# A change to a kernel

A Trainium2 kernel in raw Bass. Each change is traced through the code before it is run; then its result is given, and at the end why.

## The inputs

From the reference program:

~~~python
kernel_name = 'mk_gnn_resnorm_d4_gnn_r8_f0e264'
~~~

The reference program's inputs, by name, type and shape:

~~~text
x: float32 [1024, 512]
src: int32 [17408]
dst: int32 [17408]
edge_attr_32: float32 [17408, 32]
edge_attr_4: float32 [17408, 4]
edge_weight: float32 [17408]
L0_gnn_W_gcn: float32 [2, 512, 512]
L0_gnn_b_gcn: float32 [2, 512]
L0_gnn_W_mlp: float32 [2, 512, 512]
L0_gnn_b_mlp: float32 [2, 512]
L1_gnn_Ws: float32 [8, 512, 64]
L1_gnn_Wb: float32 [8, 64]
L1_gnn_a_w: float32 [8, 128]
L1_gnn_a_b: float32 [8]
L2_gnn_W_pre0: float32 [128, 128]
L2_gnn_b_pre0: float32 [128]
L2_gnn_W_pre1: float32 [128, 128]
L2_gnn_W_nd0: float32 [128, 128]
L2_gnn_b_nd0: float32 [128]
L2_gnn_W_nd1: float32 [128, 128]
L2_gnn_W_g1: float32 [256, 256]
L2_gnn_b_g1: float32 [256]
L2_gnn_W_g2: float32 [256, 256]
L2_gnn_b_g2: float32 [256]
L2_gnn_W_f1: float32 [32, 32]
L2_gnn_W_f2: float32 [32, 512]
L2_gnn_W_s1: float32 [384, 32]
L2_gnn_W_s2: float32 [32, 512]
L2_gnn_W_o0: float32 [128, 128]
L2_gnn_b_o0: float32 [128]
L2_gnn_W_o1: float32 [128, 128]
L3_gnn_wc: float32 [512, 512]
L3_gnn_wn: float32 [512, 512]
L3_gnn_bias: float32 [512]
~~~

## The kernel

This version passes the check below. Parts that the changes do not touch are left out, as marked.

~~~python
from contextlib import ExitStack
import concourse.bass as bass
from concourse import mybir
F32 = mybir.dt.float32
BF16 = mybir.dt.bfloat16
I32 = mybir.dt.int32
I16 = mybir.dt.int16
ALU = mybir.AluOpType
ACT = mybir.ActivationFunctionType
AX = mybir.AxisListType.X
P = 128
N = 1024
NB = N // P
D = 512
FB = D // P
E = 17408
TE = E // P
SUP = 256
TPS = SUP // P
S = E // SUP + NB - 1
T = S * TPS
GT = 8
KEYS = NB * NB
T2 = 200
DG = 4
WIN = 4
REC = 39
R_SH, R_W, R_I, R_J = 32, 36, 37, 38
LAYERS = 2
HEADS, DH = 8, 64
# ... lines 31 to 35 left out
def sbuf(c, name, shape, dtype=F32, stack=None):
    return (stack or c.stack).enter_context(c.nc.sbuf_tensor(name, shape, dtype))
def psum(c, name, shape, stack, dtype=F32):
    return stack.enter_context(c.nc.psum_tensor(name, shape, dtype))
def semaphore(c, name):
    got = c.semaphores.enter_context(c.nc.semaphore(name))
    c.used.append(got)
    return got
# ... lines 44 to 46 left out
        def _(sp):
            for one in c.used:
                sp.sem_clear(one)
    c.semaphores.close()
    c.used = []
def chained(engine, finished):
    count, before, mark, size = [0], [0], [0], [0]
    def chain(instruction):
        instruction.then_inc(finished, 1)
        count[0] += 1
        engine.wait_ge(finished, before[0] + count[0])
    def turn(i, per):
        before[0], mark[0], size[0] = i * per, count[0], per
    def close(turns):
        assert count[0] - mark[0] == size[0], (count[0] - mark[0], size[0])
        before[0], count[0] = 0, mark[0] + turns * size[0]
    return chain, turn, close
def constants(c):
# ... lines 65 to 69 left out
    c.before = sbuf(c, "before", [P, P])
    c.ones = sbuf(c, "ones", [P, P])
    c.iota_col = sbuf(c, "iota_col", [P, 1])
    made = semaphore(c, "constants_made")
    with nc.Block() as block:
        @block.gpsimd
        def _(pool):
            chain, _, _ = chained(pool, made)
            chain(nc.gpsimd.iota(c.iota_row[:], [[1, P]], base=0, channel_multiplier=0,
                                 allow_small_or_imprecise_dtypes=True))
            chain(nc.gpsimd.iota(c.iota_tile[:], [[1, T2]], base=0, channel_multiplier=0,
                                 allow_small_or_imprecise_dtypes=True))
            chain(nc.gpsimd.iota(c.iota_sup[:], [[1, S]], base=0, channel_multiplier=0,
                                 allow_small_or_imprecise_dtypes=True))
            chain(nc.gpsimd.iota(c.iota_col[:], [[0, 1]], base=0, channel_multiplier=1,
                                 allow_small_or_imprecise_dtypes=True))
            chain(nc.gpsimd.memset(c.ones[:], 1.0))
            chain(nc.gpsimd.memset(c.ident[:], 0.0))
            chain(nc.gpsimd.affine_select(out=c.ident[:], in_=c.ident[:], compare_op=ALU.not_equal, fill=1.0,
                                          base=0, pattern=[[-1, P]], channel_multiplier=1))
            chain(nc.gpsimd.memset(c.before[:], 0.0))
            chain(nc.gpsimd.affine_select(out=c.before[:], in_=c.before[:], compare_op=ALU.is_ge, fill=1.0,
                                          base=0, pattern=[[-1, P]], channel_multiplier=1))
def adjacency(c, j, i, n=1):
    return c.pair[:, j * NB + i:j * NB + i + n, 0, :]
def counts(c, j, i, n=1):
# ... lines 96 to 104 stand in the diff
        "weights_turned", "weights_turned_out", "weights_multiplied", "weights_out"))
    totals_ready, zero_made, ratio_ready, placed, cleared, past_ready, keys_ready, low_ready = (
        semaphore(c, n) for n in ("totals_ready", "zero_made", "ratio_ready", "edges_placed", "matrices_cleared",
                                  "tiles_past", "keys_of_tiles", "low_digits_hot"))
    spots_made, pairs_made, pairs_cleared, pairs_back, wide, bias_made, bias_out, key_step = (
        semaphore(c, n) for n in ("spots_made", "pairs_made", "pairs_cleared", "pairs_back",
                                  "biases_wide", "biases_multiplied", "biases_out", "key_step"))
    pairs_sent = c.stack.enter_context(nc.semaphore("pairs_sent"))
    sorted_pairs = nc.dram_tensor("sorted_pairs", [P * T2, 2], F32, kind="Internal").ap()
    HR = 3
    with ExitStack() as stack:
# ... lines 116 to 122 stand in the diff
        pairs_in = sb("pairs_in", [P, T2, 2])
        ahead = sb("keys_ahead", [P, T2 // WIN, WIN])
        slots_f = sb("slots_f", [P, T2 // WIN])
        code = sb("code", [P, TE])
        ratio = sb("ratio", [P, TE])
        in_key = sb("in_key", [P, KEYS, TE], BF16)
        tile_end = sb("tile_end", [P, KEYS])
        shift = sb("shift", [P, KEYS])
        high = sb("high", [P, TE])
        low = sb("low", [P, TE])
        hot_low = sb("hot_low", [P, HR, DG, P])
        hot_high = sb("hot_high", [P, HR, DG, 2, T2])
        zero = zeros[:].bitcast(BF16)[:, 0:2 * T2]
        one = sb("one", [P, 1])
        own_end = sb("own_end", [KEYS, KEYS])
        end_of_key = sb("end_of_key", [KEYS, 1])
        past = sb("past", [KEYS, T2])
        counts_ps = psum(c, "counts_ps", [P, 2, KEYS], stack)
        keys_ps = psum(c, "keys_ps", [P, T2], stack)
        perm_ps = psum(c, "perm_ps", [P, 2 * T2], stack)
        w_ps = [psum(c, f"w_ps{f}", [P, D], stack) for f in range(FB)]
        scratch = c.pair[:, 0:KEYS, :, :].rearrange("p k n i -> p (k n i)")
        upto = scratch[:, 0:KEYS * TE].rearrange("p (k t) -> p k t", t=TE)
        w_t = scratch[:, KEYS * TE:KEYS * TE + LAYERS * FB * D].rearrange("p (u o) -> p u o", o=D)
        free = scratch[:, KEYS * TE + LAYERS * FB * D:]
        b_wide = free[:, 0:LAYERS * FB * P].rearrange("p (l k i) -> p l k i", l=LAYERS, k=FB)
        digit_i, high_f, low_f = (free[:, LAYERS * FB * P + n * 2 * TE:LAYERS * FB * P + (n + 1) * 2 * TE]
                                  .rearrange("p (e t) -> p e t", e=2) for n in range(3))
        place, whole, part = (free[:, LAYERS * FB * P + (6 + n) * TE:LAYERS * FB * P + (7 + n) * TE] for n in range(3))
        at = LAYERS * FB * P + 9 * TE
        count, tiles, tiles_i, ends_at = (free[:, at + n * KEYS:at + (n + 1) * KEYS + n // 3] for n in range(4))
        tiles_i = tiles_i.bitcast(I32)
# ... lines 155 to 166 stand in the diff
                sp.dma_start(ends[:, 0, :], c.ins["src"].rearrange("(p t) -> p t", p=P)).then_inc(loaded, 16)
                sp.dma_start(ends[:, 1, :], c.ins["dst"].rearrange("(p t) -> p t", p=P)).then_inc(loaded, 16)
                sp.dma_start(weight[:], c.ins["edge_weight"].rearrange("(p t) -> p t", p=P)).then_inc(loaded_attr, 16)
                sp.wait_ge(zero_made, 1)
                sp.dma_start(sorted_pairs.rearrange("(p t) n -> p (t n)", p=P), zeros[:]).then_inc(pairs_cleared, 16)
                load_gcn_weights(c, sp, 0, c.first_in)
                load_gcn_inputs(c, sp)
                sp.dma_start(record[:, :, 0:32], c.ins["edge_attr_32"].rearrange("(p t) a -> p t a", p=P)) \
# ... lines 175 to 194 stand in the diff
                nc.scalar.copy(record[:, :, R_I:R_I + 2], ends[:].rearrange("p e t -> p t e")).then_inc(attrs_in, 1)
                act.wait_ge(loaded_attr, 16)
                nc.scalar.copy(record[:, :, R_W], weight[:]).then_inc(attrs_in, 1)
                nc.scalar.copy(pairs[:, :, 1], weight[:]).then_inc(pairs_made, 1)
                for u in range(LAYERS * FB):
# ... lines 200 to 209 left out
                for l in range(LAYERS):
                    nc.scalar.copy(b_wide[:, l, :, :], c.b_gcn[:, l, :].unsqueeze(2).to_broadcast([P, FB, P])) \
                        .then_inc(wide, 1)
                for n, g in enumerate(groups):
                    for k in range(DG):
                        t = g * DG + k
                        act.wait_ge(hot_ready, n * DG + k + 1)
                        nc.scalar.activation(hot_high[:, n % HR, k, 1, :], hot_high[:, n % HR, k, 0, :], ACT.Copy,
# ... lines 218 to 229 stand in the diff
                                                     bass.IndirectOffsetOnAxis(ap=spot[:, t:t + 1], axis=0),
                                                     pairs[:, t, :], None).then_inc(pairs_sent, 16)
            @block.vector
            def _(dve):
                nc.vector.memset(zeros[:], 0.0).then_inc(zero_made, 1)
                nc.vector.memset(one[:], 1.0).then_inc(zero_made, 1)
                nc.vector.memset(ends_at[:, 0:1], 0.0).then_inc(zero_made, 1)
                chain, _, _ = chained(dve, step)
                dve.wait_ge(loaded, 32)
# ... lines 239 to 243 left out
                chain(nc.vector.tensor_tensor(
                    in_key[:], key[:].unsqueeze(1).to_broadcast([P, KEYS, TE]),
                    c.iota_row[:, 0:KEYS].unsqueeze(2).to_broadcast([P, KEYS, TE]), ALU.is_equal))
                chain(nc.vector.tensor_tensor_scan(
                    scratch[:, 0:KEYS * TE], one[:].to_broadcast([P, KEYS * TE]),
                    in_key[:].rearrange("p k t -> p (k t)"), 0.0, ALU.mult, ALU.add))
                chain(nc.vector.tensor_copy(ends_at[:, 1:KEYS + 1], upto[:, :, TE - 1]))
                nc.vector.tensor_tensor(count[:], ends_at[:, 1:KEYS + 1], ends_at[:, 0:KEYS], ALU.subtract) \
# ... lines 252 to 258 left out
                dve.wait_ge(loaded_attr, 16)
# ... lines 260 to 263 left out
                chain(nc.vector.tensor_copy(tiles_i[:], tiles[:]))
                chain(nc.vector.tensor_single_scalar(tiles_i[:], tiles_i[:], 7, op=ALU.arith_shift_right))
                chain(nc.vector.tensor_copy(tiles[:], tiles_i[:]))
                chain(nc.vector.tensor_scalar(tiles[:], tiles[:], 1.0, None, ALU.max))
                chain(nc.vector.tensor_tensor_scan(tile_end[:], one[:].to_broadcast([P, KEYS]), tiles[:], 0.0,
                                                   ALU.mult, ALU.add))
# ... lines 270 to 280 stand in the diff
                    dve.wait_ge(placed, n + 1)
                    chain(nc.vector.tensor_copy(whole[:, at], place[:, at]))
                    chain(nc.vector.tensor_single_scalar(part[:, at], whole[:, at], 7, op=ALU.arith_shift_right))
                    chain(nc.vector.tensor_copy(high[:, at], part[:, at]))
                    chain(nc.vector.tensor_single_scalar(part[:, at], whole[:, at], P - 1, op=ALU.bitwise_and))
                    chain(nc.vector.tensor_copy(low[:, at], part[:, at]))
                    nc.vector.scalar_tensor_tensor(spot[:, at], low[:, at], float(T2), high[:, at], ALU.mult, ALU.add) \
                        .then_inc(spots_made, 1)
                def hot(n):
                    t = groups[n] * DG
                    if n >= HR:
                        dve.wait_ge(hot_used, n - HR + 1)
                    nc.vector.tensor_tensor(
                        hot_low[:, n % HR, :, :], c.iota_row[:].unsqueeze(1).to_broadcast([P, DG, P]),
                        low[:, t:t + DG].unsqueeze(2).to_broadcast([P, DG, P]), ALU.is_equal).then_inc(low_ready, 1)
                    for k in range(DG):
                        nc.vector.tensor_scalar(hot_high[:, n % HR, k, 0, :], c.iota_tile[:],
                                                high[:, t + k:t + k + 1], code[:, t + k:t + k + 1],
                                                ALU.is_equal, ALU.mult).then_inc(hot_ready, 1)
                digits(0)
# ... lines 301 to 313 stand in the diff
                keyed(nc.vector.tensor_scalar(c.key_of_tile[:], keys_ps[:], float(KEYS - 1), None, ALU.min))
                keys = c.key_of_tile[:].rearrange("p (w r) -> p w r", r=WIN)
                keyed(nc.vector.tensor_copy(c.first_key[:], keys[:, :, 0]))
                keyed(nc.vector.tensor_tensor(ahead[:], keys, keys[:, :, 0:1].to_broadcast([P, T2 // WIN, WIN]),
                                              ALU.subtract))
                keyed(nc.vector.tensor_copy(slots_f[:], ahead[:, :, WIN - 1]))
                for r in range(WIN - 2, -1, -1):
                    keyed(nc.vector.scalar_tensor_tensor(slots_f[:], slots_f[:], float(WIN), ahead[:, :, r], ALU.mult,
                                                         ALU.add))
                keyed(nc.vector.tensor_copy(c.slots[:], slots_f[:]))
                for n in range(len(groups) - 2, len(groups)):
                    hot(n)
                for l in range(LAYERS):
                    dve.wait_ge(bias_made, l + 1)
                    nc.vector.tensor_tensor(c.bias[:, l, :], w_ps[l][:], c.b_mlp[:, l, :], ALU.add).then_inc(bias_out, 1)
                dve.wait_ge(bias_out, LAYERS)
# ... lines 330 to 335 left out
            def _(pe):
# ... lines 337 to 357 left out
                pe.wait_ge(wide, LAYERS)
                pe.wait_ge(w_out, LAYERS * FB)
                for l in range(LAYERS):
# ... lines 361 to 365 left out
                nc.tensor.matmul(perm_ps[:], zero[:, 0:P], zero, start=True, stop=False)
                for n in range(len(groups)):
                    pe.wait_ge(low_ready, n + 1)
                    for k in range(DG):
                        pe.wait_ge(hot_w_ready, n * DG + k + 1)
# ... lines 371 to 377 stand in the diff
                nc.tensor.matmul(perm_ps[:], zero[:, 0:P], zero, start=False, stop=True).then_inc(perm_ready, 1)
def lasting_memory(c):
    c.recs = sbuf(c, "recs", [P, T, REC])
    c.i_local = sbuf(c, "i_local", [P, T])
    c.pair = sbuf(c, "pair", [P, KEYS + WIN - 1, 2, P])
# ... lines 383 to 386 left out
    c.place_i = sbuf(c, "place_i", [P, TE], I32)
    c.rows = c.nc.dram_tensor("records", [T * P, REC], F32, kind="Internal").ap()
    c.scattered = c.stack.enter_context(c.nc.semaphore("records_scattered"))
def build_adjacency(c):
    nc = c.nc
    GROUPS = T2 // GT
# ... lines 393 to 402 stand in the diff
        jl_i = sb("jl_i", [P, T2], I32)
        il = sb("il", [P, T2])
        jl = sb("jl", [P, T2])
        zero = sb("zero_build", [P, D], BF16)
        hot_j = sb("hot_j", [P, 2, GT, P])
# ... lines 408 to 413 stand in the diff
                for g in range(GROUPS):
                    t = g * GT
                    if g >= 2:
                        pool.wait_ge(weighted, (g - 1) * GT)
                        pool.wait_ge(built, (g - 1) * GT // WIN)
                    for k in range(BY_VECTOR, GT):
                        nc.gpsimd.tensor_scalar(hot_i[:, g % 2, k, 1, :], c.iota_row[:], il[:, t + k:t + k + 1], None,
                                                ALU.is_equal).then_inc(hot_i_ready, 1)
            @block.scalar
            def _(act):
                for t in range(T2):
                    g, k = t // GT, t % GT
                    if k == 0:
                        act.wait_ge(hot_j_ready, 2 * g + 2)
                    if k >= BY_VECTOR:
                        act.wait_ge(hot_i_ready, g * (GT - BY_VECTOR) + k - BY_VECTOR + 1)
                    nc.scalar.activation(hot_i[:, g % 2, k, 0, :], hot_i[:, g % 2, k, 1, :], ACT.Copy,
                                         scale=c.w_sorted[:, t:t + 1]).then_inc(weighted, 1)
            @block.vector
            def _(dve):
                chain, _, _ = chained(dve, step)
                nc.vector.memset(zero[:], 0.0).then_inc(zero_ready, 1)
                chain(nc.vector.tensor_single_scalar(il_i[:], c.code_i[:], 7, op=ALU.arith_shift_right))
                chain(nc.vector.tensor_copy(il[:], il_i[:]))
                nc.vector.tensor_scalar(il[:], il[:], -float(P), None, ALU.add).then_inc(decoded, 1)
                chain(nc.vector.tensor_single_scalar(jl_i[:], c.code_i[:], P - 1, op=ALU.bitwise_and))
                chain(nc.vector.tensor_copy(jl[:], jl_i[:]))
                def one_hot(g):
                    t = g * GT
                    if g >= 2:
                        dve.wait_ge(built, (g - 1) * GT // WIN)
                    nc.vector.tensor_tensor(
                        hot_j[:, g % 2, :, :], c.iota_row[:].unsqueeze(1).to_broadcast([P, GT, P]),
                        jl[:, t:t + GT].unsqueeze(2).to_broadcast([P, GT, P]), ALU.is_equal).then_inc(hot_j_ready, 1)
                    if g >= 2:
                        dve.wait_ge(weighted, (g - 1) * GT)
                    nc.vector.tensor_tensor(
                        hot_i[:, g % 2, 0:BY_VECTOR, 1, :], c.iota_row[:].unsqueeze(1).to_broadcast([P, BY_VECTOR, P]),
                        il[:, t:t + BY_VECTOR].unsqueeze(2).to_broadcast([P, BY_VECTOR, P]), ALU.is_equal) \
                        .then_inc(hot_j_ready, 1)
                def key_of(w):
                    return dve.value_load(c.first_key[0:1, w:w + 1], min_val=0, max_val=KEYS - 1)
# ... lines 456 to 458 left out
                for w in range(WINDOWS):
# ... lines 460 to 462 left out
                    dve.wait_ge(built, w + 1)
                    if w:
                        dve.wait_ge(added, w)
                    to = c.pair[:, bass.ds(k, WIN), :, :]
                    nc.vector.tensor_tensor(to, to, built_ps[w % RING][:], ALU.add).then_inc(added, 1)
                    done = (w + 1) * WIN
                    if done % GT == 0 and done // GT + 1 < GROUPS:
                        one_hot(done // GT + 1)
            @block.tensor
            def _(pe):
                pe.wait_ge(zero_ready, 1)
                for w in range(WINDOWS):
                    word = pe.value_load(c.slots[0:1, w:w + 1], min_val=0, max_val=WIN ** WIN - 1)
                    if w >= RING:
                        pe.wait_ge(added, w - RING + 1)
                    to = built_ps[w % RING]
                    flat = to[:].rearrange("p k n i -> p (k n i)")
                    for half in range(2):
                        nc.tensor.matmul(flat[:, half * D:half * D + D], zero[:, 0:P], zero[:], start=True, stop=False)
                    for r in range(WIN):
                        t = w * WIN + r
                        g, k = t // GT, t % GT
                        if k == 0:
                            pe.wait_ge(hot_j_ready, 2 * g + 2)
                        pe.wait_ge(weighted, t + 1)
                        if r == 0:
                            out = to[:, 0:1, :, :]
                        else:
                            out = to[:, bass.ds((word >> (2 * r)) & (WIN - 1), 1), :, :]
                        nc.tensor.matmul(out, hot_j[:, g % 2, k, :], hot_i[:, g % 2, k, :, :], start=False, stop=False)
                    for half in range(2):
                        last = nc.tensor.matmul(flat[:, half * D:half * D + 2], zero[:, 0:P], zero[:, 0:2], start=False,
                                                stop=True)
                    last.then_inc(built, 1)
def layer_norm(c, name, stack):
# ... lines 498 to 501 left out
    measured, variance_ready, root_ready = (
        semaphore(c, f"{what}_{name}") for what in ("blocks_measured", "variance_ready", "roots_ready"))
# ... lines 504 to 508 left out
    def scale(dve, chain, y, out):
# ... lines 510 to 517 left out
        for b in range(NB):
            last = nc.vector.tensor_scalar(out(b), y(b), moments[:, b, 0:1], spread[:, b:b + 1],
                                           ALU.subtract, ALU.mult)
        chain(last)
    return measure, root, scale, measured
def gat_inputs(c):
    stack = c.early_stack
    c.early = sbuf(c, "early_weights", [P, LAYERS * FB * D], F32, stack)
    c.w_mlp = c.early[:].rearrange("p (l f o) -> p l f o", l=LAYERS, f=FB)
# ... lines 527 to 529 left out
    at = (FB + 3) * D
    c.a_b = c.early[:, at:at + HEADS]
    c.offset = c.early[:, at + HEADS:at + 2 * HEADS]
    c.fold = c.early[:, at + 2 * HEADS:at + (2 + 2 * FB) * HEADS].rearrange("p (n f h) -> p n f h", n=2, f=FB)
    c.gat_in = stack.enter_context(c.nc.semaphore("gat_inputs_loaded"))
# ... lines 535 to 541 left out
def gcn_inputs(c):
    stack = c.gcn_stack
    c.w_gcn = sbuf(c, "w_gcn", [P, LAYERS, FB, D], F32, stack)
    c.b_gcn = sbuf(c, "b_gcn", [P, LAYERS, FB], F32, stack)
    c.b_mlp = sbuf(c, "b_mlp", [P, LAYERS, D], F32, stack)
    c.bias = sbuf(c, "bias_gcn", [P, LAYERS, D], F32, stack)
    c.code_i = sbuf(c, "code_i", [P, T2], I32, stack)
    c.code = sbuf(c, "code_sorted", [P, T2], F32, stack)
# ... lines 550 to 555 stand in the diff
    c.gcn_in = stack.enter_context(c.nc.semaphore("gcn_inputs_loaded"))
def load_gcn_weights(c, sp, l, loaded):
    sp.dma_start(c.w_gcn[:, l, :, :], c.ins["L0_gnn_W_gcn"][l].rearrange("(f p) o -> p f o", p=P)) \
        .then_inc(loaded, 16)
    sp.dma_start(c.w_mlp[:, l, :, :], c.ins["L0_gnn_W_mlp"][l].rearrange("(f p) o -> p f o", p=P)) \
        .then_inc(loaded, 16)
def load_gcn_inputs(c, sp):
    for l in range(LAYERS):
# ... lines 564 to 569 left out
    c.gcn_inputs_in = 16 * (4 * LAYERS - 1)
SCATTERED = 96
def scatter_records(c, t0, t1):
    for t in range(t0, t1):
        c.nc.gpsimd.indirect_dma_start(c.rows[:, :], bass.IndirectOffsetOnAxis(ap=c.place_i[:, t:t + 1], axis=0),
                                       c.recs[:, t, :], None).then_inc(c.scattered, 16)
def gcn(c):
    nc = c.nc
    layers = LAYERS
    deg_ready, safe_ready, root_ready, scaled, agg_ready, agg_out, out_ready, step, out_free = (
        semaphore(c, n) for n in ("degree_ready", "degree_safe", "degree_root", "gcn_scaled", "gcn_sums_ready",
                                  "gcn_sums_out", "gcn_out_ready", "gcn_step", "gcn_out_free"))
    degrees_turned = semaphore(c, "degrees_turned")
    again, totals_ready, sums_ready, counts_out, supers_known, places_known = (semaphore(c, n) for n in (
        "records_step", "record_totals", "record_prefix", "record_counts_out", "supers_known", "places_known"))
    numbers_summed, numbers_ready, numbers_out = (semaphore(c, n) for n in (
        "numbers_summed", "numbers_ready", "numbers_out"))
    with ExitStack() as stack:
        sb = lambda name, shape, dtype=F32: sbuf(c, name, shape, dtype, stack)
# ... lines 589 to 595 left out
        in_block = sb("in_block", [P, NB, TE])
        upto = sb("upto", [P, NB, TE])
# ... lines 598 to 604 left out
        place = sb("place_gcn", [P, TE])
        term = sb("term", [P, 2, TE])
# ... lines 607 to 611 left out
        def find_places(dve, known):
# ... lines 613 to 620 left out
            known(nc.vector.tensor_tensor_scan(sup_end[:], one[:].to_broadcast([P, NB]), sups[:], 0.0, ALU.mult,
                                               ALU.add))
            known(nc.vector.tensor_tensor(first[:], sup_end[:], sups[:], ALU.subtract))
            known(nc.vector.tensor_scalar(first[:], first[:], float(SUP), -1.0, ALU.mult, ALU.add))
            known(nc.vector.tensor_tensor(first[:], first[:], count[:, 0, :], ALU.add))
            for b in range(NB):
                known(nc.vector.scalar_tensor_tensor(term[:, b % 2, :] if b else place[:], upto[:, b, :],
                                                     first[:, b:b + 1], in_block[:, b, :], ALU.add, ALU.mult))
                if b:
                    known(nc.vector.tensor_tensor(place[:], place[:], term[:, b % 2, :], ALU.add))
            nc.vector.tensor_copy(c.place_i[:], place[:]).then_inc(places_known, 1)
# ... lines 632 to 656 left out
        with nc.Block() as block:
# ... lines 658 to 698 left out
            def _(act):
                act.wait_ge(safe_ready, 1)
                nc.scalar.activation(root_p[:], root_p[:], ACT.Sqrt).then_inc(root_ready, 1)
                for l in range(layers):
                    for half in range(2):
                        for f in range(FB):
                            u = half * FB + f
                            if l and u == 0:
                                act.wait_ge(out_ready, l * NB)
                            act.wait_ge(agg_ready, l * 2 * FB + u + 1)
                            nc.scalar.copy(agg[:, f, half * D:half * D + D], ps[u % 4][:]).then_inc(agg_out, 1)
                act.wait_ge(numbers_ready, 1)
                nc.scalar.copy(c.numbers[:], ps[3][:, 0:NB]).then_inc(numbers_out, 1)
                root(act)
            @block.sync
            def _(sp):
                load_gat_inputs(c, sp)
                sp.wait_ge(c.gat_in, c.gat_inputs_in)
            @block.gpsimd
            def _(pool):
                pool.wait_ge(places_known, 1)
                scatter_records(c, 0, SCATTERED)
            @block.vector
            def _(dve):
# ... lines 723 to 732 left out
                nc.vector.tensor_copy(totals[:], upto[:, :, TE - 1]).then_inc(totals_ready, 1)
# ... lines 734 to 768 left out
def gat(c):
    nc = c.nc
    TILES = NB * HEADS
    ZS, PS, LEAD = 4, 2, 3
    RECORDS_TURN = (TE - SCATTERED + 3) // 4
    (turned, turned_out, wx_ready, wx_out, set_up, atleast_made, mask_made, logs_ready, lnready, rows_ready, rows_taken,
     s_stored, step, sloped, topped, probs_ready, probs_turned, probs_out, sums_ready, heads_out, cols_ready, t_ready,
     leaked, heads_added, low_made, records_back) = (semaphore(c, "gat_" + n) for n in (
# ... lines 777 to 780 left out
    s_arrived = [semaphore(c, f"gat_s_arrived_{h}") for h in range(HEADS)]
    s_rows = c.nc.dram_tensor("s_rows", [HEADS, N], F32, kind="Internal").ap()
    with ExitStack() as outer:
# ... lines 784 to 800 left out
            def _(sp):
                sp.wait_ge(rows_taken, 1)
                sp.dma_start(s_rows, s_row[:]).then_inc(s_stored, 16)
                sp.wait_ge(s_stored, 16)
                for h in range(HEADS):
                    sp.dma_start(s_all[:, h, :], s_rows[h, :].partition_broadcast(P)).then_inc(s_arrived[h], 16)
# ... lines 807 to 833 left out
            def _(act):
                for b in range(NB):
                    act.wait_ge(turned, b + 1)
                    nc.scalar.copy(x_t[:, :, b * P:b * P + P], ps[b % 4][:]).then_inc(turned_out, 1)
                act.wait_ge(rows_ready, 1)
                nc.scalar.copy(s_row[:], row_ps[:].rearrange("h n i -> h (n i)")).then_inc(rows_taken, 1)
                for b in range(NB):
                    act.wait_ge(atleast_made, b + 1)
                    nc.scalar.activation(atleast[:, b % AHEAD, :, :], atleast[:, b % AHEAD, :, :], ACT.Ln) \
                        .then_inc(logs_ready, 1)
            @block.gpsimd
            def _(pool):
                nc.gpsimd.memset(wx[:, :, :, DH:DH + 1], 1.0).then_inc(set_up, 1)
# ... lines 847 to 878 left out
        with ExitStack() as stack, nc.Block() as block:
# ... lines 880 to 884 left out
            at = PS * N + 2 * D
# ... lines 886 to 890 left out
            def _(pool):
                for b in range(NB):
                    scatter_records(c, min(TE, SCATTERED + b * RECORDS_TURN), min(TE, SCATTERED + (b + 1) * RECORDS_TURN))
                    pool.wait_ge(heads_out, b + 1)
                    nc.gpsimd.tensor_tensor(c.x[:, b, :], c.x[:, b, :], head[:, b % 2, :], ALU.add) \
                        .then_inc(heads_added, 1)
            @block.sync
            def _(sp):
                sp.wait_ge(c.scattered, 16 * TE)
                sp.dma_start(c.recs[:], c.rows.rearrange("(t p) r -> p t r", p=P)).then_inc(records_back, 16)
                sp.wait_ge(records_back, 16)
# ... lines 902 to 933 left out
            def _(pe):
                def turn(n):
                    pe.wait_ge(probs_ready, n + 1)
                    if n >= 2:
                        pe.wait_ge(probs_out, n - 1)
                    for k in range(NB):
                        last = nc.tensor.transpose(turn_ps[n % 2][:, k, :], z[:, n % ZS, k * P:k * P + P], c.ident[:])
                    last.then_inc(probs_turned, 1)
                def add_up(n):
                    b, h = n // HEADS, n % HEADS
                    pe.wait_ge(probs_out, n + 1)
                    if b >= 2 and h == 0:
                        pe.wait_ge(heads_out, b - 1)
                    at = (h % 4) * (DH + 1)
                    for k in range(NB):
                        last = nc.tensor.matmul(sum_ps[b % 2][:, h // 4, at:at + DH + 1], prob_t[:, n % PS, k, :],
                                                wx[:, k, h, :], start=(k == 0), stop=(k == NB - 1))
                    last.then_inc(sums_ready, 1)
                for n in range(TILES):
                    turn(n)
                    if n:
                        add_up(n - 1)
                add_up(TILES - 1)
# ... lines 957 to 1002 left out
HID = 32
# ... lines 1004 to 1014 left out
def interaction(c):
    nc = c.nc
    with ExitStack() as stack:
        c.far = nc.dram_tensor("far_rows", [N, FAR], F32, kind="Internal").ap()
# ... lines 1019 to 1029 left out
def interaction_nodes(c):
    nc = c.nc
    (front_in, back_in, late_in, turned, turned_out, step, square_ready, norm_ready, g1_ready, hid_ready, g2_ready,
     gate_ready, xg_ready, p0_ready, p0_out, near_ready, near_out, self_ready, table_ready, stored) = (
        semaphore(c, "node_" + n) for n in (
# ... lines 1035 to 1037 left out
    f1_cleared, first_part, rest_step, own_biased = (semaphore(c, "node_" + n) for n in (
        "f1_cleared", "first_part", "rest_step", "own_biased"))
    places_turned, places_out, places_made = (semaphore(c, "places_" + n) for n in ("turned", "out", "made"))
    FRONT, BACK, LATE = 16 * 5, 16 * 6, 16 * 9
    with ExitStack() as stack, nc.Block() as block:
        sb = lambda name, shape, dtype=F32: sbuf(c, name, shape, dtype, stack)
# ... lines 1044 to 1065 left out
        def _(sp):
# ... lines 1067 to 1091 left out
            rows = c.far.rearrange("(b p) r -> p b r", p=P)
            sp.wait_ge(near_out, NB)
            sp.dma_start(rows[:, :, 0:X_AT - P1_AT], near_rows[:, :, P1_AT:X_AT]).then_inc(stored, 16)
# ... lines 1095 to 1102 left out
        def _(pool):
            nc.gpsimd.memset(c.w_f1[:], 0.0).then_inc(f1_cleared, 1)
            chain, _, _ = chained(pool, rest_step)
            for b in range(NB):
                pool.wait_ge(first_part, b + 1)
                r = rest[:, b % 2, :]
                chain(nc.gpsimd.tensor_tensor(r, near_rows[:, b, :], c.near[:, b, 0, :], ALU.subtract))
                chain(nc.gpsimd.tensor_copy(c.near[:, b, 1, :], r))
                chain(nc.gpsimd.tensor_tensor(c.near[:, b, 2, :], r, c.near[:, b, 1, :], ALU.subtract))
# ... lines 1112 to 1244 left out
        def _(dve):
            chain, _, _ = chained(dve, step)
            nc.vector.scalar_tensor_tensor(
                c.i_local[:].rearrange("p (s k) -> p s k", k=TPS),
                c.block_of_sup[:].unsqueeze(2).to_broadcast([P, S, TPS]), -float(P),
                c.recs[:, :, R_I].rearrange("p (s k) -> p s k", k=TPS), ALU.mult, ALU.add).then_inc(places_made, 1)
# ... lines 1251 to 1269 left out
            for half in range(2):
                dve.wait_ge(self_ready, FB * half + FB)
                nc.vector.tensor_tensor(c.sums[:, blocks_of(half), 0, :], blocked(ps[half][:]),
                                        b_nd[:].unsqueeze(1).to_broadcast([P, FB, MUL]), ALU.add).then_inc(own_biased, 1)
def interaction_edges(c):
    nc = c.nc
    (hot_t_ready, near_ready, prod_ready, ip_ready, turned, turned_out, hid_ready, soft_step, soft_shifted, filtered,
     filter_out, weights_ready, dots_ready, thirds_ready, firsts_ready, vectors_ready, step, msgs_ready, hot_ready,
     sums_ready, sums_added, half_made, index_made, q_ready) = (semaphore(c, "edge_" + n) for n in (
# ... lines 1279 to 1282 left out
    places_arrived = [semaphore(c, f"places_arrived_{g}") for g in range(3)]
# ... lines 1284 to 1287 left out
    def freed(engine, signal, u, ring, per=1):
        if u >= ring:
            engine.wait_ge(signal, (u - ring + 1) * per)
    with ExitStack() as stack, nc.Block() as block:
        sb = lambda name, shape, dtype=F32: sbuf(c, name, shape, dtype, stack)
# ... lines 1293 to 1297 left out
        hot = sb("hot", [P, 2, TPS, P])
# ... lines 1299 to 1313 left out
        def _(sp):
            for u in range(S):
                freed(sp, hot_t_ready, u, 3)
                sp.dma_start(places[:, u % 3, :], c.local_rows[u * SUP:u * SUP + SUP].partition_broadcast(P)) \
                    .then_inc(places_arrived[u % 3], 16)
        @block.gpsimd
        def _(pool):
# ... lines 1321 to 1344 left out
            def thirds(u):
# ... lines 1346 to 1348 left out
                nc.gpsimd.tensor_tensor(
                    msg[b][:, :, 1:4, :], far[:, r, :, 4 * MUL:].rearrange("p k (m v) -> p k m v", m=3),
                    weight[:, b, :, 2:3, :].to_broadcast([P, TPS, 3, MUL]), ALU.mult).then_inc(thirds_ready, 1)
# ... lines 1352 to 1354 left out
        def _(pe):
# ... lines 1356 to 1387 left out
            def filters(u):
                pe.wait_ge(soft_shifted, u + 1)
                freed(pe, weights_ready, u, 1)
                for n, to in ((0, f_ps[:, 0, :]), (1, f_ps[:, 1, :]), (2, s_ps[:, 0, :]), (3, s_ps[:, 1, :])):
                    rows = slice(n * HID, n * HID + HID)
# ... lines 1393 to 1412 left out
        def _(act):
# ... lines 1414 to 1441 left out
            def scale_vectors(u):
                act.wait_ge(ip_ready, u * 2 + 2)
                r = u % UNROLL
                for k in range(TPS):
                    for m in range(3):
                        at = R_SH + 1 + m
# ... lines 1448 to 1451 left out
            def scale_firsts(u):
                act.wait_ge(firsts_ready, u + 1)
                for k in range(TPS):
                    for m in BY_ACT[k]:
                        at = R_SH + 1 + m
# ... lines 1457 to 1461 left out
        def _(dve):
# ... lines 1463 to 1483 left out
            def shift(u):
# ... lines 1485 to 1499 left out
            def messages(u):
# ... lines 1501 to 1510 left out
                nc.vector.tensor_tensor(scaled(0), scaled(0), scaled(1), ALU.add).then_inc(step, 1)
                dve.wait_ge(step, u * 2 + 1)
                nc.vector.tensor_tensor(scaled(0), scaled(0), scaled(2), ALU.add).then_inc(step, 1)
                dve.wait_ge(thirds_ready, u + 1)
                dve.wait_ge(firsts_ready, u + 1)
                for k in range(TPS):
                    for m in BY_DVE[k]:
                        at = R_SH + 1 + m
# ... lines 1519 to 1521 left out
                dve.wait_ge(step, u * 2 + 2)
# ... lines 1523 to 1533 left out
def interaction_out(c):
    nc = c.nc
    turned, turned_out, out_ready, step = (semaphore(c, "inter_out_" + n) for n in (
# ... lines 1537 to 1544 left out
        def _(dve):
            chain, _, _ = chained(dve, step)
            for b in range(NB):
                dve.wait_ge(out_ready, b + 1)
                got = ps_out[b % 4]
                chain(nc.vector.tensor_tensor(scalars[:, b % 2, :], got[:, 0:MUL], c.b_o[:], ALU.add))
                vectors = c.x[:, b, MUL:D].rearrange("p (u m) -> p m u", m=3)
                nc.vector.scalar_tensor_tensor(vectors, vectors, 2.0, got[:, MUL:D].rearrange("p (m u) -> p m u", m=3),
                                               ALU.mult, ALU.add)
                chain(nc.vector.scalar_tensor_tensor(c.x[:, b, 0:MUL], c.x[:, b, 0:MUL], 2.0, scalars[:, b % 2, :],
                                                     ALU.mult, ALU.add))
                measure(b, c.x[:, b, :])
            scale(dve, chain, lambda b: c.x[:, b, :], lambda b: c.x[:, b, :])
        @block.scalar
        def _(act):
            for b in range(NB):
                act.wait_ge(turned, b + 1)
                nc.scalar.copy(sums_t[:, :, b * P:b * P + P], ps[b % 4][:].rearrange("p (f n) -> p f n", f=4)) \
                    .then_inc(turned_out, 1)
            root(act)
        @block.tensor
        def _(pe):
            for b in range(NB):
                if b >= 4:
                    pe.wait_ge(turned_out, b - 3)
                for f in range(4):
                    last = nc.tensor.transpose(ps[b % 4][:, f * P:f * P + P], c.sums[:, b, f, :],
                                               c.ident[:])
                last.then_inc(turned, 1)
            for b in range(NB):
                pe.wait_ge(turned_out, b + 1)
                if b >= 4:
                    pe.wait_ge(measured, b - 3)
                for f in range(4):
                    last = nc.tensor.matmul(ps_out[b % 4][:, f * P:f * P + P], sums_t[:, f, b * P:b * P + P],
                                            c.w_o[:, min(f, 1), :], start=True, stop=True)
                last.then_inc(out_ready, 1)
def graph_conv(c):
    nc = c.nc
    (loaded, scaled, turned, turned_out, agg_ready, agg_out, biased, out_ready, out_taken, measured, settled, padded,
     rooted, normed, stored) = (semaphore(c, "conv_" + n) for n in (
         "loaded", "rows_scaled", "turned", "turned_out", "sums_ready", "sums_out", "biased", "out_ready", "out_taken",
         "measured", "moments_ready", "variance_ready", "root_ready", "normed", "stored"))
    inverted = semaphore(c, "conv_inverted")
    with ExitStack() as stack, nc.Block() as block:
        sb = lambda name, shape, dtype=F32: sbuf(c, name, shape, dtype, stack)
# ... lines 1591 to 1605 left out
        def _(sp):
            for to, name in ((w_c, "L3_gnn_wc"), (w_n, "L3_gnn_wn")):
                sp.dma_start(to[:], c.ins[name].rearrange("(f p) o -> p f o", p=P)).then_inc(loaded, 16)
            sp.dma_start(bias[:], c.ins["L3_gnn_bias"].partition_broadcast(P)).then_inc(loaded, 16)
            for b in range(NB):
                sp.wait_ge(normed, b + 1)
                sp.dma_start(c.out[b * P:b * P + P, :], c.x[:, b, :]).then_inc(stored, 16)
            sp.wait_ge(stored, 16 * NB)
        @block.tensor
        def _(pe):
# ... lines 1616 to 1634 left out
            pe.wait_ge(loaded, 48)
# ... lines 1636 to 1648 left out
        def _(act):
            for u in range(2 * FB):
                half, f = u // FB, u % FB
                act.wait_ge(agg_ready, u + 1)
                nc.scalar.copy(agg_t[:, f, half * D:half * D + D], agg_ps[u % 3][:]).then_inc(agg_out, 1)
                act.wait_ge(turned, u + 1)
                nc.scalar.copy(x_t[:, :, u * P:u * P + P], turn_ps[u % 2][:]).then_inc(turned_out, 1)
            for b in range(NB):
                act.wait_ge(padded, b + 1)
                nc.scalar.activation(spread[:, b:b + 1], spread[:, b:b + 1], ACT.Sqrt).then_inc(rooted, 1)
        @block.vector
        def _(dve):
# ... lines 1661 to 1668 left out
            dve.wait_ge(loaded, 48)
# ... lines 1670 to 1691 left out
def build_program(nc, ins, out):
    with ExitStack() as stack:
        c = Core()
        c.nc, c.stack, c.semaphores, c.used = nc, stack, ExitStack(), []
        c.ins, c.out = ins, out
        c.gathered = [stack.enter_context(nc.semaphore(f"gathered_{g}")) for g in range(UNROLL * TPS)]
# ... lines 1698 to 1734 left out
~~~

## The check

Each version is built for the chip and then run in the instruction-level simulator with its race detector on. The run must end, and the outputs must be finite and agree with the reference within bounds. A version can fail by a data race, a semaphore race, a deadlock, NaN or inf, wrong values, a read of memory that it has not written, or a refusal by the build. The simulator fills memory that was never written with NaN and refuses most reads of bytes that still belong to an earlier tile. The race detector takes semaphore waits and drains, with what follows from them, as order. Queue order serves between TensorE's matmuls and transposes, except in the row-tile case below; on another engine it does not order a compute instruction's write after an earlier compute instruction's read, whatever the distance. It also counts as data races, when nothing orders them, two engines on one PSUM bank and 32-partition quadrant, reads included; two matmuls from different row tiles of one tiling mode into one bank and quadrant; and two Pool instructions in which different Q7 cores both read or both write the same 16 partitions, the cores being counted from each operand's start partition. A wait on an engine's compute instruction covers its earlier compute instructions. Most reads of SBUF or PSUM bytes last written under another tensor's name are refused, padding included.

## Change 1, to the kernel above

~~~diff
--- before.py
+++ after.py
@@ -96,9 +96,9 @@
     return c.pair[:, j * NB + i:j * NB + i + n, 1, :]
 def order_edges(c):
     nc = c.nc
-    loaded, loaded_attr, step, attrs_in, attr32_in, filled, dummy_made = (semaphore(c, n) for n in (
+    loaded, loaded_attr, step, attrs_in, attr32_in, tiles_counted, dummy_made = (semaphore(c, n) for n in (
         "edges_loaded", "attributes_loaded", "order_step", "attributes_copied", "attributes_32_loaded",
-        "records_filled", "empty_record_made"))
+        "tiles_counted", "empty_record_made"))
     sums_ready, hot_ready, hot_w_ready, hot_used, perm_ready, weights_there = (semaphore(c, n) for n in (
         "prefix_ready", "places_hot", "weights_hot", "places_hot_used", "sorted_ready", "weights_there"))
     w_turned, w_turned_out, w_ready, w_out = (semaphore(c, "first_" + n) for n in (
@@ -116,7 +116,6 @@
         sb = lambda name, shape, dtype=F32: sbuf(c, name, shape, dtype, stack)
         ends = sb("ends", [P, 2, TE], I32)
         weight = sb("weight", [P, TE])
-        dummy = sb("empty_record", [P, REC])
         zeros = sb("zeros", [P, 2 * T2])
         pairs = sb("pairs", [P, TE, 2])
         spot = sb("spot", [P, TE], I32)
@@ -155,12 +154,13 @@
         key = free[:, at + 4 * KEYS + 1:at + 4 * KEYS + 1 + TE].bitcast(BF16)[:, 0:TE]
         digit_i, whole, part = digit_i.bitcast(I32), whole.bitcast(I32), part.bitcast(I32)
         record = c.recs[:, 0:TE, :]
-        HALF = TE // 2
-        GROUPS = TE // DG
-        BY_PE = (9, 10)
-        groups = [n * HALF // DG + g for n in range(2) for g in range(BY_PE[n])]
-        sent = [range(n * HALF + BY_PE[n] * DG, n * HALF + HALF) for n in range(2)]
+        QUARTERS = (0, 36, 68, 104, TE)
+        BY_PE = (6, 5, 6, 5)
+        groups = [QUARTERS[n] // DG + g for n in range(4) for g in range(BY_PE[n])]
+        ready = [sum(BY_PE[0:n]) for n in range(5)]
+        sent = [range(QUARTERS[n] + BY_PE[n] * DG, QUARTERS[n + 1]) for n in range(4)]
         SENT = sum(len(tiles) for tiles in sent)
+        flat = c.pair[:].rearrange("p k n i -> p (k n i)")
         with nc.Block() as block:
             @block.sync
             def _(sp):
@@ -175,20 +175,18 @@
                     .then_inc(attr32_in, 16)
                 sp.dma_start(record[:, :, R_SH:R_SH + 4], c.ins["edge_attr_4"].rearrange("(p t) a -> p t a", p=P)) \
                     .then_inc(attr32_in, 16)
-                sp.wait_ge(dummy_made, 2)
-                sp.dma_start(c.rows.rearrange("(t p) r -> p t r", p=P), dummy[:].unsqueeze(1).to_broadcast([P, T, REC])) \
-                    .then_inc(filled, 16)
-                sp.wait_ge(spots_made, 2)
                 sp.wait_ge(bias_made, LAYERS)
-                sp.dma_start(c.pair[:].rearrange("p k n i -> p k (n i)"),
-                             zeros[:, 0:2 * P].unsqueeze(1).to_broadcast([P, KEYS + WIN - 1, 2 * P])) \
-                    .then_inc(cleared, 16)
+                sp.wait_ge(tiles_counted, 1)
+                for k0, k1 in ((KEYS * TE // (2 * P), KEYS + WIN - 1), (0, KEYS * TE // (2 * P))):
+                    if k0 == 0:
+                        sp.wait_ge(spots_made, 4)
+                    sp.dma_start(flat[:, k0 * 2 * P:k1 * 2 * P].rearrange("p (k n) -> p k n", n=2 * P),
+                                 zeros[:, 0:2 * P].unsqueeze(1).to_broadcast([P, k1 - k0, 2 * P])).then_inc(cleared, 16)
                 sp.wait_ge(pairs_sent, 16 * SENT)
                 sp.dma_start(pairs_in[:].rearrange("p t n -> p (t n)"), sorted_pairs.rearrange("(p t) n -> p (t n)", p=P)) \
                     .then_inc(pairs_back, 16)
                 sp.wait_ge(attr32_in, 32)
-                sp.wait_ge(filled, 16)
-                sp.wait_ge(cleared, 16)
+                sp.wait_ge(cleared, 32)
             @block.scalar
             def _(act):
                 act.wait_ge(loaded, 32)
@@ -218,12 +216,13 @@
                                              scale=ratio[:, t:t + 1]).then_inc(hot_w_ready, 1)
             @block.gpsimd
             def _(pool):
-                nc.gpsimd.memset(dummy[:], 0.0).then_inc(dummy_made, 1)
+                nc.gpsimd.memset(c.dummy[:], 0.0).then_inc(dummy_made, 1)
                 pool.wait_ge(dummy_made, 1)
-                nc.gpsimd.memset(dummy[:, R_I:R_I + 1], -1.0).then_inc(dummy_made, 1)
+                nc.gpsimd.memset(c.dummy[:, R_I:R_I + 1], -1.0).then_inc(dummy_made, 1)
+                pool.wait_ge(dummy_made, 2)
                 pool.wait_ge(pairs_cleared, 16)
                 pool.wait_ge(pairs_made, 2)
-                for n in range(2):
+                for n in range(4):
                     pool.wait_ge(spots_made, n + 1)
                     for t in sent[n]:
                         nc.gpsimd.indirect_dma_start(sorted_pairs[:, :],
@@ -270,11 +269,13 @@
                 chain(nc.vector.tensor_tensor(shift[:], tile_end[:], tiles[:], ALU.subtract))
                 chain(nc.vector.tensor_scalar(shift[:], shift[:], float(P), -1.0, ALU.mult, ALU.add))
                 chain(nc.vector.tensor_tensor(shift[:], shift[:], counts_ps[:, 0, :], ALU.add))
-                chain(nc.vector.tensor_tensor(shift[:], shift[:], ends_at[:, 0:KEYS], ALU.subtract))
+                last = nc.vector.tensor_tensor(shift[:], shift[:], ends_at[:, 0:KEYS], ALU.subtract)
+                last.then_inc(tiles_counted, 1)
+                dve.wait_ge(tiles_counted, 1)
                 def digits(n):
-                    at = slice(n * HALF, n * HALF + HALF)
+                    at, size = slice(QUARTERS[n], QUARTERS[n + 1]), QUARTERS[n + 1] - QUARTERS[n]
                     chain(nc.vector.tensor_tensor(upto[:, :, at], upto[:, :, at],
-                                                  shift[:].unsqueeze(2).to_broadcast([P, KEYS, HALF]), ALU.add))
+                                                  shift[:].unsqueeze(2).to_broadcast([P, KEYS, size]), ALU.add))
                     chain(nc.vector.tensor_tensor(upto[:, :, at], upto[:, :, at], in_key[:, :, at], ALU.mult))
                     nc.vector.tensor_reduce(place[:, at], upto[:, :, at].rearrange("p k t -> p t k"), AX, ALU.add) \
                         .then_inc(placed, 1)
@@ -301,13 +302,17 @@
                 for n in range(HR):
                     hot(n)
                 digits(1)
-                for n in range(HR, 6):
+                for n in range(HR, ready[1] + 1):
                     hot(n)
+                digits(2)
+                for n in range(ready[1] + 1, ready[2] + 1):
+                    hot(n)
+                digits(3)
                 chain(nc.vector.tensor_tensor(own_end[:], c.ident[0:KEYS, 0:KEYS], tile_end[0:KEYS, :], ALU.mult))
                 chain(nc.vector.tensor_reduce(end_of_key[:], own_end[:], AX, ALU.add))
                 nc.vector.tensor_scalar(past[:], c.iota_tile[0:KEYS, :], end_of_key[:, 0:1], None, ALU.is_ge) \
                     .then_inc(past_ready, 1)
-                for n in range(6, len(groups) - 2):
+                for n in range(ready[2] + 1, len(groups) - 2):
                     hot(n)
                 dve.wait_ge(keys_ready, 1)
                 keyed, _, _ = chained(dve, key_step)
@@ -371,7 +376,7 @@
                         last = nc.tensor.matmul(perm_ps[:], hot_low[:, n % HR, k, :], hot_high[:, n % HR, k, :, :],
                                                 start=False, stop=False)
                     last.then_inc(hot_used, 1)
-                    if n == 6:
+                    if n == ready[2] + 1:
                         pe.wait_ge(past_ready, 1)
                         nc.tensor.matmul(keys_ps[:], c.ones[0:KEYS, :], past[:], start=True, stop=True) \
                             .then_inc(keys_ready, 1)
@@ -393,10 +398,10 @@
     WINDOWS = T2 // WIN
     RING = 3
     BY_VECTOR = 3
-    step, hot_j_ready, hot_i_ready, weighted, built, added, decoded, zero_ready = (
+    step, hot_j_ready, hot_i_ready, weighted, built, added, decoded, zero_ready, filled = (
         semaphore(c, n) for n in (
             "adjacency_step", "targets_hot", "sources_hot", "sources_weighted", "block_built", "block_added",
-            "codes_split", "zero_ready"))
+            "codes_split", "zero_ready", "records_filled"))
     with ExitStack() as stack:
         sb = lambda name, shape, dtype=F32: sbuf(c, name, shape, dtype, stack)
         il_i = sb("il_i", [P, T2], I32)
@@ -408,6 +413,11 @@
         hot_i = sb("hot_i", [P, 2, GT, 2, P])
         built_ps = [psum(c, f"built_ps{b}", [P, WIN, 2, P], stack) for b in range(RING)]
         with nc.Block() as block:
+            @block.sync
+            def _(sp):
+                sp.dma_start(c.rows.rearrange("(t p) r -> p t r", p=P),
+                             c.dummy[:].unsqueeze(1).to_broadcast([P, T, REC])).then_inc(filled, 16)
+                sp.wait_ge(filled, 16)
             @block.gpsimd
             def _(pool):
                 pool.wait_ge(decoded, 1)
@@ -550,6 +560,7 @@
     c.first_key = sbuf(c, "first_key", [P, T2 // WIN], I32, stack)
     c.slots = sbuf(c, "slots", [P, T2 // WIN], I32, stack)
     c.i_block = sbuf(c, "i_block", [P, TE], F32, stack)
+    c.dummy = sbuf(c, "empty_record", [P, REC], F32, stack)
     c.key_of_tile = sbuf(c, "key_of_tile", [P, T2], F32, stack)
     c.w_sorted = sbuf(c, "w_sorted", [P, T2], F32, stack)
     c.first_in = stack.enter_context(c.nc.semaphore("first_weights_loaded"))
~~~

### Trace

1. The diff in order, without judgement.
   - Semaphore `filled` leaves `order_edges`; `tiles_counted` takes its place.
   - SBUF `dummy` leaves the local stack. It returns last as `c.dummy`, [P, REC], in `gcn_inputs`.
   - `HALF`, `GROUPS`, `BY_PE = (9, 10)` become `QUARTERS`, `BY_PE = (6, 5, 6, 5)` and `ready`. A view `flat` of `c.pair` is added.
   - On the sync queue, the fill of `c.rows` goes. The clear of `c.pair` is cut in two DMAs with waits on `tiles_counted` and `spots_made`; the final waits become `cleared` 32.
   - On Pool, the memsets go to `c.dummy`, there is a wait on `dummy_made` 2, and the scatter loop has 4 rounds.
   - On Vector, the last op on `shift` increments `tiles_counted`; `digits` works on quarters; the order of `hot` and `digits` changes.
   - On TensorE, the `keys_ps` matmul moves from `n == 6` to `n == ready[2] + 1`.
   - `build_adjacency` gains a sync function that fills `c.rows`, with a semaphore `filled`.

2. Sizes of the split. TE = 17408/128 = 136, DG = 4. Groups: quarter 0 starts at 0/4 and gives 0..5 (tiles 0-23); quarter 1 gives 9..13 (tiles 36-55); quarter 2 gives 17..22 (68-91); quarter 3 gives 26..30 (104-123). `sent` is 24-35, 56-67, 92-103, 124-135, 48 tiles in all. Together with 88 tiles by PE this is 136, each tile once. `ready` = [0, 6, 11, 17, 22]. `pairs_sent` is awaited at 16 * 48, matching the scatters. The partition closes.

3. Does `hot(n)` ever read digits not yet made? `digits(0)` comes before n = 0, 1, 2. `digits(1)` comes before `range(3, 7)`, where n = 6 is tile 36, in quarter 1. `digits(2)` comes before `range(7, 12)`, where n = 11 is tile 68, in quarter 2. `digits(3)` comes before `range(12, 20)`, whose n = 17 is tile 104. The last two, 20 and 21, come after the keys. Each `high` and `low` copy goes through `chain`, which waits, so the reads are ordered.

4. Is there a cycle at the keys? TensorE issues the keys matmul after group 12 and waits for `past_ready`. Vector increments `past_ready` before `hot(12)`. `hot(15)` needs `hot_used` 13, which TensorE gives at the end of group 12, before that wait. Vector waits for `keys_ready` after `hot(19)`, which needs `hot_used` 17; TensorE reaches that without the later groups. No cycle.

5. The chaining of `shift`. The old `chain(...)` on the final subtraction becomes `last.then_inc(tiles_counted, 1)` and `dve.wait_ge(tiles_counted, 1)`. An instruction takes one order from this as it did from `step`. The chain counter is not advanced and `step` is not incremented, so later chained counts agree.

6. The first clearing DMA, by element offsets in `c.pair`. `KEYS * TE // (2 * P)` = 64 * 136 / 256 = 8704/256 = 34 exactly, and KEYS + WIN - 1 = 67. The first trip clears k 34..66, elements 8704 to 17152 of each partition. The second clears 0 to 8704, which is exactly `upto`.

7. What lives in 8704 to 17152? `w_t` takes 8704 to 12800 (LAYERS*FB*D = 4096). `free` starts at 12800. `b_wide` takes 1024, to 13824. `digit_i`, `high_f`, `low_f` take 3 * 272 = 816, to 14640. `place`, `whole`, `part` sit at `LAYERS * FB * P + (6 + n) * TE`, so `place` is 14640-14776, `whole` 14776-14912, `part` 14912-15048. Then `count`, `tiles`, `tiles_i`, `ends_at` take 257, to 15305, and `key` follows. All end below 16384, inside the first clear.

8. Which of these are dead when the first clear starts? It starts after `sp.wait_ge(bias_made, LAYERS)` and `sp.wait_ge(tiles_counted, 1)`. `w_t` and `b_wide` were read by TensorE's matmuls up to and including the bias work, covered by `bias_made`. `tiles` and `ends_at` are last read by the `shift` ops, covered by `tiles_counted`. Those close.

9. Are `place`, `whole` and `part` dead too? After `tiles_counted`, `digits(n)` issues `tensor_reduce(place[:, at], ...)`, then `chain(nc.vector.tensor_copy(whole[:, at], place[:, at]))`, then the shift and mask into `part[:, at]` and the copies from it. All four quarters write and read these bytes, and all come after the increment of `tiles_counted` on Vector. `spots_made` 4 covers them, but the loop applies that wait only `if k0 == 0`, to the second DMA. The version before waited for `spots_made` 2, both halves, before clearing anything.

10. Could `bias_made` supply the missing order? It is incremented by TensorE before the loop over groups. Vector's `hot(3)` waits for `hot_used` 1, which TensorE gives after its group 0, hence after the bias matmuls. `digits(2)` and `digits(3)` come after `hot(3)` in Vector's queue, so they follow the bias matmuls. The DMA becomes free to start at the same event, and nothing in Vector's stream waits on `cleared`. So the DMA's zeros into `place[:, 68:136]`, `whole` and `part` stand unordered against Vector's writes and reads of the same bytes. The Trainium skill's DMA page states that the ordering a kernel author has is the completion semaphore; no such wait is made by Vector. On a timing that loses, zeroed places would also mis-sort edges, but the detector needs only the missing order.

11. Is the second DMA sound? It waits for `spots_made` 4. Each `spot` op is behind chained ops that read `upto`, and a wait on it covers earlier Vector work. The other quarters' `upto` are used up by then. It closes.

12. The moved fill. `c.dummy` is allocated outside `order_edges`, both memsets are awaited on Pool, and the read in `build_adjacency` comes in a later block. The fill is awaited there by `sp.wait_ge(filled, 16)`, while `scatter_records` runs in `gcn`, later. `cleared` reaches 32 from two DMAs and is awaited at 32 only. Pool's own new wait is harmless. Growth is 156 bytes moved between stacks.

13. Ranking. One fault was found: the clear of `c.pair` from block 34 up starts once `tiles_counted` and `bias_made` arrive, while `place`, `whole` and `part` in the same bytes are still worked by the later quarters of `digits`. It is unordered on every schedule and is met within `order_edges`, before any output. The forecast is a data race in SBUF between the sync queue's DMA and Vector.

Verdict before the run: it fails with a data race (chance of passing: 4 in 100).

### Result

The version failed with a data race.

~~~text
RaceCondition: Single-core race (core 0)
WRITE(pair) without proper synchronization with prior op READ(pair) which is DVE instruction #31, but this WRITE is only synchronized with DVE instructions through #27. The current op is SDMA packets on HWDGE queue of SP (qSPDynamicHW) engines 0,1,2,3,4,5,6,7,8,9,10,11,12,13,14,15 (#15 on engine 0).
Prior Instruction I-550 : DVE TensorCopy wait:S[edges_placed]>=1 out=[dt.int32@pair_set+14776:[[17152, 128], [1, 36]]] in=[dt.float32@pair_set+14640:[[17152, 128], [1, 36]]]  update:S[order_step]++1
Current Instruction I-107 :  SP DMACopy wait:S[tiles_counted]>=1 out=[dt.float32@pair_set+8704:[[17152, 128], [256, 33], [1, 256]]] in=[dt.float32@zeros_set:[[400, 128], [0, 33], [1, 256]]] queue=qSPDynamicHW mode=Copy oob_is_err=True cce_op=AluOpType.bypass single_packet=False ant_dge_precooked=False  update:S[matrices_cleared]+=16
~~~

## Trying a fix

Step 9 found it. I-550 is the quarter 0 copy from `place` (+14640) to `whole` (+14776), DVE #31; the DMA I-107, 33 blocks from +8704, is ordered only through #27. Blocks 57 onward must wait for `spots_made` 4; blocks 34 to 56 may stay early.

~~~diff
--- before.py
+++ after.py
@@ -178,6 +178,8 @@
                 sp.wait_ge(bias_made, LAYERS)
                 sp.wait_ge(tiles_counted, 1)
-                for k0, k1 in ((KEYS * TE // (2 * P), KEYS + WIN - 1), (0, KEYS * TE // (2 * P))):
-                    if k0 == 0:
+                early = KEYS * TE // (2 * P)
+                late = (KEYS * TE + LAYERS * FB * (D + P) + 6 * TE) // (2 * P)
+                for k0, k1 in ((early, late), (late, KEYS + WIN - 1), (0, early)):
+                    if k0 == late:
                         sp.wait_ge(spots_made, 4)
                     sp.dma_start(flat[:, k0 * 2 * P:k1 * 2 * P].rearrange("p (k n) -> p k n", n=2 * P),
@@ -187,5 +189,5 @@
                     .then_inc(pairs_back, 16)
                 sp.wait_ge(attr32_in, 32)
-                sp.wait_ge(cleared, 32)
+                sp.wait_ge(cleared, 48)
             @block.scalar
             def _(act):
~~~

The early clear now ends at block 57, element 14592, below `place` at 14640. Blocks 57 to 66 and then 0 to 33 follow the wait for `spots_made` 4, which covers every use of `place`, `whole`, `part` and `upto`. The three DMAs add 48 to `cleared`, awaited in full. The remaining risk is a late reader of `digit_i`, `high_f` or `low_f` in left-out lines, or a second fault elsewhere that this race hid; both look unlikely. Chance of passing: 88 in 100.

The patched version passed the check.

The run confirms the patch in the simulator; the patched version was not run on a chip. It cures the fault, since every use of `place`, `whole` and `part` now precedes their clearing. The cause's "Blocks 57 onward must wait" asks too much: those views end at 15048, in block 58. By the printed lines, blocks 59 to 66 could stay early, through a further range, so their early clear is given up needlessly. For the end of `count`, in block 59, this rests on left-out lines, which hold its reader. The run does not test `late` apart from `cleared` 48.

## Why change 1 failed

Where no drain or barrier stands between, a clear may start only after waits that together cover the other engines' last access to every view in its bytes. The rule comes from the message and from the Trainium skill's DMA page, which leaves the author the semaphore wait as the means of ordering. Before the change, one wait on `spots_made` 2, its full count then, stood ahead of the whole clear.

A chip is exposed too (not run): the overview page calls unsynchronised access to the same memory a real hazard. Zeros may replace places before they are read, or a later `digits` may leave its values in the cleared matrix.

The trace in hindsight. The forecast before the first run was right. Step 9 decided it, and the ranges of steps 6 and 7 hold. The message names quarter 0, while step 10 argues with quarters 2 and 3; both are unordered.

Step 8 (readers of `w_t` and `b_wide`) and step 10 (`bias_made` before the groups) rest partly on left-out TensorE lines. Step 8 also passed over `digit_i`, `high_f`, `low_f`, `count`, `tiles_i` and `key`. The last printed read of `tiles_i`, the copy into `tiles`, comes before the increment of `tiles_counted`. The patched version still clears `digit_i`, `high_f` and `low_f` up to 14592 early, and its pass settles those for the check. It clears `count` and `key` after `spots_made` 4, so it does not show that their early clear was safe. The pass likewise settles the moved fill and the key order of steps 4 and 12. No second fault showed.

To carry over. When a clear of a region that doubles as scratch is split and its first part started earlier, list every scratch view by element range and check, for each one that shares bytes with that part, that its last access is covered by the waits that stand ahead of that part.
